# A change to a kernel

A Trainium2 kernel in raw Bass. Each change is traced through the code before it is run; then its result is given, and at the end why.

## The inputs

From the reference program:

~~~python
kernel_name = 'mk_conv_seq_d2_conv_nhwc64_r4_99efa2'
~~~

The reference program's inputs, by name, type and shape:

~~~text
x: float32 [4, 64, 64, 16]
L0_conv_g1: float32 [16]
L0_conv_b1: float32 [16]
L0_conv_g2: float32 [16]
L0_conv_b2: float32 [16]
L0_conv_w_te: float32 [16, 32]
L0_conv_b_te: float32 [32]
L0_conv_w_fc: float32 [64, 64]
L0_conv_b_fc: float32 [64]
L0_conv_w_tp: float32 [32, 16]
L0_conv_b_tp: float32 [16]
L0_conv_w_fe: float32 [16, 32]
L0_conv_b_fe: float32 [32]
L0_conv_w_dw: float32 [3, 3, 1, 32]
L0_conv_b_dw: float32 [32]
L0_conv_w_fp: float32 [32, 16]
L0_conv_b_fp: float32 [16]
L1_conv_w_hidden: float32 [16, 192]
L1_conv_w_qkv: float32 [3, 3, 192, 192]
L1_conv_w_out: float32 [64, 16]
L1_conv_ln1_scale: float32 [16]
L1_conv_ln1_bias: float32 [16]
L1_conv_ln2_scale: float32 [64]
L1_conv_ln2_bias: float32 [64]
~~~

## The kernel

This version passes the check below. Parts that the changes do not touch are left out, as marked.

~~~python
from contextlib import ExitStack
import numpy as np
import concourse.bass as bass
from concourse import mybir
F32 = mybir.dt.float32
ACT = mybir.ActivationFunctionType
ALU = mybir.AluOpType
AX = mybir.AxisListType
P = 128
NB, S, C = 4, 64, 16
G2 = NB // 2
H0 = 32
U = S // 2 + 1
S2 = S + 2
HID = 192
CH = HID // 3
SL, NC = 32, 30
TAPS = 9
KH = TAPS * C // 2
UV = U * S
EPS0, EPS1 = 1e-3, 1e-6
NX = 4
NW = S // NX
WJ = NX + 2
KW = WJ * C + WJ
WARM = 6
FPN = 96
def columns(*sizes):
    at, place = 0, {}
    for name, n in sizes:
        place[name] = (at, at + n)
        at += n
    return place, at
FIRST, NFIRST = columns(("f1c", 2 * U), ("f1s", 2 * U), ("mask", 2 * NB), ("sign", 1))
MORE, NMORE = columns(("dre", S), ("dim", S), ("selre", S), ("selim", S), ("ev", 2 * S), ("e2re", P), ("e2im", P), ("ident", P),
                      ("dq", P), ("inv", P), ("mean", 2 * C))
TAPC, NTAPC = columns(("tapsel", 3 * NX * KW), ("rep", KW), ("onessel", KW), ("one1", KW))
HALVES = [[(t, C * (t % 4), 0, C) for t in range(4 * hf, 4 * hf + 4)] + [(8, 4 * C, 8 * hf, 8)] for hf in range(2)]
HW = 2 * KH - C
VECS = "b_te b1 g1 b_fc g2 b2 b_dw ln2_scale ln2_bias ln1_scale ln1_bias".split()
WTS, NWTS = columns(("teT", NB * C), ("te", H0), ("fc", 4 * H0), ("fc2", 4 * H0), ("vecs", len(VECS)), ("tp", 2 * C), ("fe", H0),
                    ("bfe", H0), ("dw9", H0), ("wfp", FPN), ("wo", 2 * C), ("b_tp", C), ("b_fp", C), ("hid", 2 * (HW + 2 * KH)))
def constants():
    first, more, taps = np.zeros((P, NFIRST)), np.zeros((P, NMORE)), np.zeros((C, NTAPC))
    def put(name, a):
        for place, k in ((FIRST, first), (MORE, more), (TAPC, taps)):
            if name in place:
                lo, hi = place[name]
                k[:a.shape[0], lo:hi] = a.reshape(a.shape[0], hi - lo)
# ... lines 50 to 95 left out
    def tile(m):
        t = np.zeros((8, 2, 8, 2, 64))
        for q in range(2):
            t[:, q, :, q, :] = m.reshape(64, 8, 8).transpose(2, 1, 0)
        return t.reshape(P, P)
# ... lines 101 to 104 left out
    for dy in range(3):
        for dx in range(3):
# ... lines 107 to 111 left out
    put("rep", np.concatenate([np.tile(np.eye(C), (1, WJ)), np.zeros((C, WJ))], 1))
# ... lines 113 to 120 left out
def laid_out(i):
    w = np.zeros((P, NWTS), np.float32)
    def put(name, a, row=0, at=0):
        lo = WTS[name][0] + at
        w[row:row + a.shape[0], lo:lo + a.shape[1]] = a
# ... lines 126 to 132 left out
    for n, v in enumerate(VECS):
        a = i[("L1_conv_" if v.startswith("ln") else "L0_conv_") + v]
        put("vecs", np.tile(a, copies.get(v, 1))[:, None], at=n)
# ... lines 136 to 143 left out
    put("b_tp", np.broadcast_to(i["L0_conv_b_tp"], (P, C)))
    put("b_fp", np.broadcast_to(i["L0_conv_b_fp"], (P, C)))
    for q in range(2):
        hid = i["L1_conv_w_hidden"][:, 96 * q:96 * q + 96].T
        put("hid", hid, at=(HW + 2 * KH) * q + KH - C)
        for hf in range(2):
            put("hid", hid[:, 8 * hf:8 * hf + 8], at=(HW + 2 * KH) * q + HW + KH * hf + KH - 8)
    wq = i["L1_conv_w_qkv"].transpose(2, 1, 0, 3).reshape(2, HID // 2, TAPS * HID).transpose(1, 0, 2)
    return w, np.ascontiguousarray(wq)
def two_blocks(nc, x, weights, wqkv, first, more, taps, ones_rows, out):
    with ExitStack() as ctx:
        def sb(name, shape):
            return ctx.enter_context(nc.sbuf_tensor(name, shape, F32))
        def sem(name):
            return ctx.enter_context(nc.semaphore(name))
        bank = [ctx.enter_context(nc.psum_tensor(f"bank{i}", [P, 512], F32)) for i in range(8)]
        padded = nc.dram_tensor("padded", (C, NB, S2, S2), F32, kind="Internal").ap()
        kf, km, kt, wt = sb("kf", [P, NFIRST]), sb("km", [P, NMORE]), sb("kt", [C, NTAPC]), sb("wt", [P, NWTS])
        def const(name, rows=P):
            for place, k in ((FIRST, kf), (MORE, km), (TAPC, kt), (WTS, wt)):
                if name in place:
                    lo, hi = place[name]
                    return k[0:min(rows, k.shape[0]), lo:hi]
        def vec(name, rows=P):
            n = WTS["vecs"][0] + VECS.index(name)
            return wt[0:rows, n:n + 1]
        xt = sb("xt", [P, G2, S, C])
        x1 = sb("x1", [P, G2, S, C])
        x2 = sb("x2", [P, G2, S, C])
        xc = sb("xc", [P, G2, S, C])
        sq = sb("sq", [P, G2, S, C])
        zp = sb("zp", [P, G2, S2, C])
        st = sb("st", [P, G2, 4, S])
        spec = sb("spec", [P, 2 * UV])
        f1 = spec[:, 0:UV].rearrange("p (u b c) -> p u b c", u=U, b=NB)
        hc = spec[:, UV:2 * UV]
        tr = sb("tr", [P, G2, 8, 2, S])
        UW = S * S2
        arena = sb("arena", [P, 4 * UW])
        sp = arena[:, 0:UV]
        gl = arena[:, 2176:2176 + 4096].rearrange("p (i b n) -> p i b n", i=2, b=NB)
        ht = arena[:, 6272:6272 + 4096].rearrange("p (u n) -> p u n", u=S)
        yy = arena[:, 10368:10368 + 4096].rearrange("p (j q r x) -> p j q r x", j=8, q=4, r=2)
        uw = arena[:, 0:NW * NB * S2].rearrange("p (t b y) -> p t b y", t=NW, b=NB)
        gd = arena[:, 4224:4224 + NW * NB * S].rearrange("p (t b y) -> p t b y", t=NW, b=NB)
        ui = arena[0:KH, :].rearrange("p (i h x y) -> p i h x y", i=2, h=2, x=S)
        smix = sb("smix", [P, 2 * NB])
        wmix1 = sb("wmix1", [P, NB, 2, 2 * H0])
        hb = sb("hb", [H0, 2])
# ... lines 193 to 195 left out
        wfe = sb("wfe", [KW, H0])
        wdw = sb("wdw", [KW, 3, NX, H0])
        wq = sb("wq", [HID // 2, 2, TAPS, HID])
        wc = sb("wc", [KH, 2, HID])
        wo1 = sb("wo1", [P, 2 * C])
        wo2 = sb("wo2", [P, 2 * C])
        eps = sb("eps", [P, 2 + 8])
        tile = sb("tile", [KH, 2, 2, 4, P])
        qk = sb("qk", [P, 2, 2, 4, CH])
        kh = sb("kh", [P, 2, 4, 3, SL])
        tp = sb("tp", [P, 2, 2, 4, 2, SL])
# ... lines 207 to 211 left out
        vo = four(zp[:, :, :, :].rearrange("p g x c -> p (g x c)")[:, 0:2048])
        stt = x1[:, :, :, :].rearrange("p g x c -> p (g x c)").rearrange("p (s n) -> p s n", s=8)
        ot = xt
        ld_x0, ld_x1, ld_first, ld_more, ld_taps, ld_w, ld_q, ld_ones, ld_zero = map(
            sem, "ld_x0 ld_x1 ld_first ld_more ld_taps ld_w ld_q ld_ones ld_zero".split())
        ready0 = sem("ready0")
        smix_done, te_mm, dw_w_mm, wc_mm = map(sem, "smix_done te_mm dw_w_mm wc_mm".split())
        fe_ready, mix_ready, wfe_ready, wdw_ready, wc_ready, wo_ready = map(
            sem, "fe_ready mix_ready wfe_ready wdw_ready wc_ready wo_ready".split())
        chain, act_chain = sem("chain"), sem("act_chain")
        centred, squared, var_sum, sd_done, z_done = map(sem, "centred squared var_sum sd_done z_done".split())
        f1_mm, f1_dve, f1_act, f2_mm, f2_ev = map(sem, "f1_mm f1_dve f1_act f2_mm f2_ev".split())
        m1_mm, gelu1, m2_mm, m2_ev, ht_mm, ht_ev = map(sem, "m1_mm gelu1 m2_mm m2_ev ht_mm ht_ev".split())
        i1_mm, i1_dve, i1_act, i2_mm, x1_done = map(sem, "i1_mm i1_dve i1_act i2_mm x1_done".split())
        xb_done, zp_zero, x1b_done, uw_zero = map(sem, "xb_done zp_zero x1b_done uw_zero".split())
        w_mm, w_act, w_dve = sem("w_mm"), sem("w_act"), sem("w_dve")
        dw_mm, gelu2, fp_mm, x2_done = sem("dw_mm"), sem("gelu2"), sem("fp_mm"), sem("x2_done")
        tr_mm, tr_ev = sem("tr_mm"), sem("tr_ev")
        st_dma = [sem(f"st_dma{b}") for b in range(NB)]
        im_ld = [sem("im_ld0"), sem("im_ld1")]
        tiled, qk_mm, qk_ev, v_mm, v_ev = sem("tiled"), sem("qk_mm"), sem("qk_ev"), sem("v_mm"), sem("v_ev")
        f_mm, k_ev, prod, comb, p_mm, p_ev, o_mm, o_ev, osq, vo_done = map(
# ... lines 234 to 237 left out
        def spans(n):
            return slice(512 * n, min(512 * n + 512, UV))
        def f1_evac(copy, j):
            g, c4 = divmod(j, 4)
            src = bank[j][:, 0:4 * 2 * U].rearrange("p (c b u) -> p c b u", c=4, b=2)
            return copy(f1[:, :, 2 * g:2 * g + 2, 4 * c4:4 * c4 + 4].rearrange("p u b c -> p c b u"), src)
        def w_evac(copy, j):
            g, t4 = divmod(j, 4)
            src = bank[t4][0:WJ * C, :].rearrange("p (t b y) -> p t b y", t=4, b=2)
            return copy(uw[0:WJ * C, 4 * t4:4 * t4 + 4, 2 * g:2 * g + 2, 1:S + 1], src)
        def gd_of(j):
            g, t4 = divmod(j, 4)
            return gd[:, 4 * t4:4 * t4 + 4, 2 * g:2 * g + 2, :]
        @block.sync
        def _(sp_):
            xin = x.rearrange("(g b) y x c -> g (b y) x c", g=G2)
            sp_.dma_start(xt[:, 0], xin[0]).then_inc(ld_x0, 16)
            sp_.dma_start(xt[:, 1], xin[1]).then_inc(ld_x1, 16)
            sp_.dma_start(km[:, :], more).then_inc(ld_more, 16)
            sp_.dma_start(wq[:, :, :, :].rearrange("p q t n -> p q (t n)"), wqkv).then_inc(ld_q, 16)
            sp_.wait_ge(m2_mm, 5)
            sp_.dma_start(uw[WJ * C:KW, :, :, :].rearrange("p t b y -> p (t b y)"), ones_rows).then_inc(ld_ones, 16)
            n = (S - 1) * S2 + S
            for b in range(NB):
                g, b2 = divmod(b, 2)
                sp_.wait_ge(ld_zero, 32)
                sp_.wait_ge(tr_ev, 2 * (g + 1))
                for xx in range(8):
                    dst = padded[:, b, 1 + xx:1 + xx + 57:8, 1:S + 1]
                    sp_.dma_start(dst, tr[C * xx:C * xx + C, g, :, b2, :]).then_inc(st_dma[b], 16)
                if b >= 2:
                    sp_.wait_ge(tiled, 8 * (b - 1))
                sp_.wait_ge(st_dma[b], 16 * 8)
                if b == 1:
                    sp_.wait_ge(fp_mm, 8)
                for hf in range(2):
                    for t, row, c0, n_c in HALVES[hf]:
                        dx, dy = divmod(t, 3)
                        src = padded[c0:c0 + n_c, b].rearrange("c x y -> c (x y)")[:, dx * S2 + dy:dx * S2 + dy + n]
                        sp_.dma_start(ui[row:row + n_c, 1 - b % 2, hf].rearrange("p x y -> p (x y)")[:, 0:n], src).then_inc(im_ld[b % 2], 16)
            ov = out.rearrange("(g b) y x c -> g (b y) x c", g=G2)
            for u in range(8):
                g, q = divmod(u, 4)
                sp_.wait_ge(out_add, u + 1)
                sp_.dma_start(ov[g, 32 * q:32 * q + 32], ot[32 * q:32 * q + 32, g]).then_inc(out_st, 16)
            sp_.wait_ge(out_st, 16 * 8)
        @block.gpsimd
        def _(pool):
            pool.memset(eps[:, 0:1], EPS0).then_inc(ready0, 1)
            pool.memset(eps[:, 1:2], EPS1).then_inc(ready0, 1)
            pool.memset(tr[:, :, :, :, :], 0.0).then_inc(ready0, 1)
            pool.memset(ht[:, U:S, :], 0.0).then_inc(ready0, 1)
            pool.memset(zp[:, :, 0:S2:S2 - 1, :], 0.0).then_inc(zp_zero, 1)
            pool.wait_ge(ld_first, 16)
            pool.wait_ge(ld_w, 16)
            pool.tensor_scalar(smix[:, :], const("mask"), vec("g1"), None, ALU.mult).then_inc(smix_done, 1)
            pool.wait_ge(ready0, 4)
            zrow = tr[:, :, :, :, :].rearrange("p g x b y -> p (g x b y)")
            flat = padded.rearrange("c b x y -> (c b x y)")
            for lo in (0, P * 2048):
                n = min(P * 2048, C * NB * S2 * S2 - lo)
                if lo:
                    pool.wait_ge(ld_zero, 16)
                pool.dma_start(flat[lo:lo + n].rearrange("(p n) -> p n", p=P), zrow[:, 0:n // P]).then_inc(ld_zero, 16)
            def per_channel(name):
                return const(name).rearrange("p (a c) -> p a c", a=1).broadcast_to([P, S, C])
            for g in range(G2):
                pool.wait_ge(centred, g + 1)
                pool.tensor_tensor(xt[:, g], xt[:, g], per_channel("b_tp"), ALU.add).then_inc(xb_done, 1)
            pool.wait_ge(m2_mm, 5)
            pool.memset(uw[0:WJ * C, :, :, 0:S2:S2 - 1], 0.0).then_inc(uw_zero, 1)
            for g in range(G2):
                pool.wait_ge(centred, G2 + g + 1)
                pool.tensor_tensor(x1[:, g], x1[:, g], per_channel("b_fp"), ALU.add).then_inc(x1b_done, 1)
            def times_v(m):
                u, k = divmod(m, 4)
                pool.wait_ge(o_ev, m + 1)
                if u >= 2:
                    pool.wait_ge(r_mm, u - 1)
                pool.tensor_tensor(vo[:, u % 2, k, :], vs[:, u % 2, k, :], os_[:, u % 2, k, :], ALU.mult).then_inc(vo_done, 1)
            for m in range(32):
                pool.wait_ge(prod, m + 1)
                if m >= 2:
                    pool.wait_ge(p_mm, m - 1)
                t, o = tp[:, m % 2], pr[:, m % 2]
                pool.tensor_tensor(o[:, :, 0, 0:NC], t[:, 0, :, 0, 0:NC], t[:, 0, :, 1, 0:NC], ALU.subtract)
                pool.tensor_tensor(o[:, :, 1, 0:NC], t[:, 1, :, 0, 0:NC], t[:, 1, :, 1, 0:NC], ALU.add)
                pool.tensor_copy(o[:, :, :, NC:SL], t[:, 0, :, :, NC:SL]).then_inc(comb, 1)
                if m >= 1:
                    times_v(m - 1)
            times_v(31)
        @block.scalar
        def _(act):
            act.dma_start(kf[:, :], first).then_inc(ld_first, 16)
            act.dma_start(wt[:, :], weights).then_inc(ld_w, 16)
            act.dma_start(kt[:, :], taps).then_inc(ld_taps, 16)
            tables = []
            def load_table(func):
                act.activation(eps[:, 2 + len(tables):3 + len(tables)], eps[:, 0:1], func)
                tables.append(func)
            def square(k, g):
                act.wait_ge(centred, 2 * k + g + 1)
                act.activation(sq[:, g], xc[:, g], ACT.Square).then_inc(squared, 1)
            def deviation(k, g):
                act.wait_ge(var_sum, 2 * k + g + 1)
                act.activation(st[:, g, 2, :], st[:, g, 1, :], ACT.Sqrt, bias=eps[:, k // 2:k // 2 + 1], scale=1.0 / C).then_inc(sd_done, 1)
# ... lines 344 to 349 left out
            act.activation(feg[:, :], const("fe", C), ACT.Copy, scale=vec("g2", C)).then_inc(fe_ready, 1)
            act.activation(brep[:, :], const("onessel", C), ACT.Copy, scale=vec("b2", C)).then_inc(fe_ready, 1)
            deviation(0, 0)
            deviation(0, 1)
            act.activation(wo1[:, :], const("wo"), ACT.Copy, scale=vec("ln2_scale")).then_inc(wo_ready, 1)
            act.activation(wo2[:, :], const("wo"), ACT.Copy, scale=vec("ln2_bias")).then_inc(wo_ready, 1)
            act.wait_ge(ld_first, 16)
            act.activation(wmix2[:, :], const("tp"), ACT.Copy, scale=const("sign")).then_inc(mix_ready, 1)
            act.wait_ge(smix_done, 1)
            act.wait_ge(te_mm, 1)
            for b in range(NB):
                for s in range(2):
                    act.activation(wmix1[:, b, s, :], bank[7][:, 0:2 * H0], ACT.Copy,
                                   scale=smix[:, NB * s + b:NB * s + b + 1]).then_inc(mix_ready, 1)
            act.activation(hb[:, 0:1], bank[7][0:H0, 64:65], ACT.Identity, bias=vec("b_te", H0)).then_inc(act_chain, 1)
            act.wait_ge(act_chain, 1)
            act.activation(hb[:, 1:2], hb[:, 0:1], ACT.Copy, scale=float(S * S)).then_inc(mix_ready, 1)
            for j in range(1, 8, 2):
                act.wait_ge(f1_mm, j + 1)
                f1_evac(act.copy, j).then_inc(f1_act, 1)
            load_table(ACT.Gelu)
            for n in range(5):
                w = spans(n).stop - spans(n).start
                for b in range(NB):
                    act.wait_ge(m1_mm, NB * n + b + 1)
                    if n >= 2:
                        act.wait_ge(m2_mm, n - 1)
                    act.activation(gl[:, n % 2, b, 0:w], bank[4 + b][:, 0:w], ACT.Gelu, bias=vec("b_fc")).then_inc(gelu1, 1)
            load_table(ACT.Sqrt)
            for j in (1, 3, 4, 5, 6, 7):
                act.wait_ge(i1_mm, j + 1)
                act.copy(yy[:, j].rearrange("p q r x -> p (q r x)"), bank[j % 4][:, :]).then_inc(i1_act, 1)
            square(1, 0)
            deviation(1, 0)
            for j in range(4):
                act.wait_ge(w_mm, j + 1)
                if j == 0:
                    act.wait_ge(m2_mm, 5)
                w_evac(act.copy, j).then_inc(w_act, 1)
            square(1, 1)
            deviation(1, 1)
            for g in range(G2):
# ... lines 392 to 394 left out
                    act.activation(gd_of(j), bank[4 + j % 4][:, :].rearrange("p (t b y) -> p t b y", t=4, b=2),
                                   ACT.Gelu, bias=vec("b_dw")).then_inc(gelu2, 1)
                load_table(ACT.Sqrt)
                if g == 1:
                    act.wait_ge(wc_mm, 1)
                    act.copy(wc[:, :, :].rearrange("p h n -> p (h n)"), bank[2][0:KH, 0:2 * HID]).then_inc(wc_ready, 1)
                square(2, g)
                deviation(2, g)
            for n in range(32 + 7):
                if n < 32:
# ... lines 405 to 411 left out
                    if u >= 2:
                        act.wait_ge(c_mm, u - 1)
                        act.wait_ge(vo_done, 4 * u - 4)
                    act.copy(vs[:, u % 2, k, :], bank[2][:, 0:256]).then_inc(v_ev, 1)
                m = n - 2
                if 0 <= m < 32:
# ... lines 418 to 447 left out
        def _(dve):
            done = [0]
            def link(ins_):
                ins_.then_inc(chain, 1)
                done[0] += 1
                dve.wait_ge(chain, done[0])
            def bc(a):
                return a.rearrange("p (x a) -> p x a", a=1).broadcast_to([P, S, C])
            def centre(g, src):
                link(dve.tensor_reduce(out=st[:, g, 0, :], in_=src[:, g], axis=AX.X, op=ALU.add))
                dve.scalar_tensor_tensor(out=xc[:, g], in0=bc(st[:, g, 0, :]), scalar=-1.0 / C, in1=src[:, g],
                                         op0=ALU.mult, op1=ALU.add).then_inc(centred, 1)
            def normalise(k, g, dst):
                dve.wait_ge(squared, 2 * k + g + 1)
                dve.tensor_reduce(out=st[:, g, 1, :], in_=sq[:, g], axis=AX.X, op=ALU.add).then_inc(var_sum, 1)
                dve.wait_ge(sd_done, 2 * k + g + 1)
                link(dve.reciprocal(st[:, g, 3, :], st[:, g, 2, :]))
                dve.tensor_tensor(dst, xc[:, g], bc(st[:, g, 3, :]), ALU.mult).then_inc(z_done, 1)
# ... lines 466 to 491 left out
            dve.tensor_tensor(wdw[:, :, :, :].rearrange("p a b h -> p (a b) h"), bank[6][0:KW, 0:384].rearrange("p (a h) -> p a h", h=H0),
                              wfe[:, :].rearrange("p (a h) -> p a h", a=1).broadcast_to([KW, 3 * NX, H0]), ALU.mult).then_inc(wdw_ready, 1)
            for g in range(G2):
                dve.wait_ge(xb_done, g + 1)
# ... lines 496 to 507 left out
            for j in range(4, 8):
                dve.wait_ge(w_mm, j + 1)
                w_evac(dve.tensor_copy, j).then_inc(w_dve, 1)
            for g in range(G2):
                dve.wait_ge(x1b_done, g + 1)
                for j in range(4 * g, 4 * g + 4):
                    t4 = j % 4
                    tx = lambda a: a[:, g, 16 * t4:16 * t4 + 16, :].rearrange("p (t x) c -> p t (x c)", t=4)
                    dve.wait_ge(fp_mm, j + 1)
                    dve.tensor_tensor(tx(x2), bank[j][:, 0:4 * FPN].rearrange("p (t n) -> p t n", t=4)[:, :, 0:NX * C],
                                      tx(x1), ALU.add).then_inc(x2_done, 1)
                dve.wait_ge(x2_done, 4 * g + 4)
                centre(g, x2)
                normalise(2, g, xc[:, g])
                if g == 0:
                    dve.wait_ge(ld_zero, 32)
                for i in range(2):
                    dve.wait_ge(tr_mm, 2 * g + i + 1)
                    dve.tensor_scalar(tr[:, g, 4 * i:4 * i + 4], bank[2 * g + i][:, :].rearrange("p (t b y) -> p t b y", t=4, b=2),
                                      vec("ln1_scale"), vec("ln1_bias"), ALU.mult, ALU.add).then_inc(tr_ev, 1)
            def gather(n):
                u, k = divmod(n, 4)
                b, yh = divmod(u, 2)
                if n % 8 == 0:
                    dve.wait_ge(im_ld[b % 2], 16 * 10 * (b // 2 + 1))
                if n >= 2:
                    dve.wait_ge(v_mm, n - 1)
                for hf in range(2):
                    src = ui[:, 1 - b % 2, hf, 16 * k:16 * k + 16, 32 * yh:32 * yh + 32].rearrange("p x (t y) -> p t x y", t=2)
                    o = dve.tensor_copy(tile[:, n % 2, hf].rearrange("p (t h) (x y) -> p t (h x) y", t=2, x=8), src)
                o.then_inc(tiled, 1)
            gather(0)
            for n in range(32 + 9):
# ... lines 541 to 581 left out
        def _(pe):
            mm = pe.matmul
            def keep_warm(times):
                for _ in range(times):
                    mm(bank[6][:, :], ht[:, U:U + 2, :].rearrange("p u n -> p (u n)"), ht[:, U + 2:U + 10, :].rearrange("p u n -> p (u n)"),
                       start=True, stop=True)
            pe.wait_ge(ready0, 4)
            keep_warm(WARM)
            pe.wait_ge(ld_w, 16)
            fc = const("fc", H0).rearrange("h (r n) -> h r n", r=2)
            for r in range(2):
                mm(bank[7][64 * r:64 * r + 64, 0:2 * H0], const("teT", H0), fc[:, r, :], start=True, stop=True)
            mm(bank[7][0:H0, 64:65], const("te", C), vec("b1", C), start=True, stop=True).then_inc(te_mm, 1)
            def depthwise_weights():
                pe.wait_ge(ld_taps, 16)
                for i in range(3 * NX):
                    lo = TAPC["tapsel"][0] + KW * i
                    mm(bank[6][0:KW, H0 * i:H0 * i + H0], kt[0:TAPS, lo:lo + KW], const("dw9", TAPS), start=True, stop=True)
                pe.wait_ge(fe_ready, 2)
                mm(bank[6][0:KW, 384:384 + H0], const("rep", C), feg[:, :], start=True, stop=False)
                mm(bank[6][0:KW, 384:384 + H0], brep[:, :], const("fe", C), start=False, stop=False)
                mm(bank[6][0:KW, 384:384 + H0], const("one1", 1), const("bfe", 1), start=False, stop=True).then_inc(dw_w_mm, 1)
            def conv_weights():
                pe.wait_ge(ld_q, 16)
                pe.wait_ge(x2_done, 4)
                for hf in range(2):
                    for i, (t, row, _, n_c) in enumerate(HALVES[hf]):
                        for q in range(2):
                            lo = WTS["hid"][0] + (HW + 2 * KH) * q + (KH - C - row if n_c == C else HW + KH * hf)
                            last = mm(bank[2][0:KH, HID * hf:HID * hf + HID], wt[0:HID // 2, lo:lo + KH], wq[:, q, t, :],
                                      start=(i + q == 0), stop=(i == 4 and q == 1))
                last.then_inc(wc_mm, 1)
            pe.wait_ge(ld_first, 16)
            for j in range(8):
                g, c4 = divmod(j, 4)
                if j == 4:
                    keep_warm(1)
                if j == 7:
                    pe.wait_ge(mix_ready, 10)
                pe.wait_ge(z_done, g + 1)
                for c in range(4):
                    for r, name in enumerate(("f1c", "f1s")):
                        last = mm(bank[j][64 * r:64 * r + 64, 2 * U * c:2 * U * (c + 1)], sq[:, g, :, 4 * c4 + c], const(name),
                                  start=True, stop=True)
                last.then_inc(f1_mm, 1)
            pe.wait_ge(ld_more, 16)
            pe.wait_ge(f1_act, 4)
            pe.wait_ge(f1_dve, 4)
# ... lines 630 to 635 left out
            def ht_step(m):
                pe.wait_ge(m2_ev, m + 1)
                if m >= 2:
                    pe.wait_ge(ht_ev, m - 1)
                for u in range(8 * m, min(8 * m + 8, U)):
                    for r, name in enumerate(("selre", "selim")):
                        last = mm(bank[2 + m % 2][64 * r:64 * r + 64, S * (u % 8):S * (u % 8) + S],
                                  hc[:, S * u:S * u + S], const(name), start=True, stop=True)
                last.then_inc(ht_mm, 1)
            def mix2(n):
                w = spans(n).stop - spans(n).start
                pe.wait_ge(gelu1, NB * n + NB)
                if n >= 2:
                    pe.wait_ge(m2_ev, n - 1)
                for b in range(NB):
                    last = mm(bank[n % 2][H0 * b:H0 * b + H0, 0:w], wmix2[:, :], gl[:, n % 2, b, 0:w], start=True, stop=True)
                last.then_inc(m2_mm, 1)
            for n in range(5):
                w = spans(n).stop - spans(n).start
                pe.wait_ge(f2_ev, 5 if n == 0 else n + 1)
                for b in range(NB):
                    if n >= 1:
                        pe.wait_ge(gelu1, NB * (n - 1) + b + 1)
                    if n == 0:
                        mm(bank[4 + b][:, 0:1], const("fc2", H0), hb[:, 1:2], start=True, stop=True)
                    mm(bank[4 + b][:, 0:w], wmix1[:, b].rearrange("p s n -> p (s n)"), sp[:, spans(n)],
                       start=(n > 0), stop=True, skip_group_check=(n == 0)).then_inc(m1_mm, 1)
                if n >= 1:
                    mix2(n - 1)
# ... lines 665 to 668 left out
            ht_step(4)
            depthwise_weights()
            pe.wait_ge(ht_ev, 5)
            pe.wait_ge(ready0, 4)
            for g in range(G2):
                for j in range(4 * g, 4 * g + 4):
                    for c in range(4):
# ... lines 676 to 681 left out
                for j in range(2 * g, 2 * g + 2):
                    cols = slice(32 * (j % 2), 32 * (j % 2) + 32)
                    if j == 2:
                        pe.wait_ge(wdw_ready, 1)
                    for r, name in enumerate(("e2re", "e2im")):
                        src = yy[:, 4 * g:4 * g + 4, :, r, cols].rearrange("p j q x -> p (j q) x")
                        last = mm(bank[4 + j][:, :], const(name), src, start=(r == 0), stop=(r == 1))
                    last.then_inc(i2_mm, 1)
            def windows(g):
                pe.wait_ge(z_done, G2 + g + 1)
                for t4 in range(4):
                    if g == 1:
                        pe.wait_ge(w_act, t4 + 1)
                    for t in range(4):
                        x0 = NX * (4 * t4 + t)
                        last = pe.transpose(bank[t4][0:WJ * C, P * t:P * t + P], zp[:, g, x0:x0 + WJ, :].rearrange("p x c -> p (x c)"),
                                            const("ident"))
                    last.then_inc(w_mm, 1)
            def depthwise(j):
                g, t4 = divmod(j, 4)
                if g == 0:
                    pe.wait_ge(w_act, t4 + 1)
                    pe.wait_ge(x1_done, 4)
                else:
                    pe.wait_ge(w_dve, t4 + 1)
                    pe.wait_ge(gelu2, j - 3)
                for dy in range(3):
                    last = mm(bank[4 + t4][:, :], wdw[:, dy].rearrange("p x h -> p (x h)"), uw[0:KW, 4 * t4:4 * t4 + 4, 2 * g:2 * g + 2, dy:dy + S],
                              start=(dy == 0), stop=(dy == 2))
                last.then_inc(dw_mm, 1)
            def project(j):
                g, t4 = divmod(j, 4)
                pe.wait_ge(gelu2, j + 1)
                if g == 0:
                    pe.wait_ge(w_dve, t4 + 1)
                for t in range(4):
                    last = mm(bank[j][:, FPN * t:FPN * (t + 1)], gd[:, 4 * t4 + t, 2 * g:2 * g + 2, :].rearrange("p b y -> p (b y)"),
                              const("wfp"), start=True, stop=True)
                last.then_inc(fp_mm, 1)
            def channel_major(g):
                pe.wait_ge(z_done, 2 * G2 + g + 1)
                if g == 1:
                    pe.wait_ge(wc_ready, 1)
                for i in range(2):
                    for t in range(4):
                        x0 = 8 * (4 * i + t)
                        last = pe.transpose(bank[2 * g + i][:, P * t:P * t + P], xc[:, g, x0:x0 + 8, :].rearrange("p x c -> p (x c)"), const("ident"))
                    last.then_inc(tr_mm, 1)
            pe.wait_ge(i1_act, 6)
            windows(0)
            pe.wait_ge(uw_zero, 1)
            pe.wait_ge(ld_ones, 16)
            for j in range(4):
                depthwise(j)
# ... lines 736 to 741 left out
            channel_major(0)
            for j in range(4, 8):
                project(j)
            conv_weights()
            channel_major(1)
            pe.wait_ge(tr_ev, 4)
            pe.wait_ge(x2_done, 8)
            pe.wait_ge(wo_ready, 2)
            for n in range(32 + 9):
                if n < 32:
                    u, k = divmod(n, 4)
                    b, yh = divmod(u, 2)
                    pe.wait_ge(tiled, n + 1)
                    if n >= 2:
                        pe.wait_ge(qk_ev, n - 1)
                    for t in range(4):
                        for hf in range(2):
                            last = mm(bank[n % 2][:, P * t:P * t + P], tile[:, n % 2, hf, t, :], wc[:, hf, 0:2 * CH],
                                      start=(hf == 0), stop=(hf == 1))
                    last.then_inc(qk_mm, 1)
                    if n >= 1:
                        pe.wait_ge(v_ev, n)
                    for hf in range(2):
                        for h in range(2):
                            src = tile[:, n % 2, hf, h::2, :]
                            last = mm(bank[2][64 * h:64 * h + 64, 0:256], wc[:, hf, 2 * CH:3 * CH], src, start=(hf == 0), stop=(hf == 1))
                    last.then_inc(v_mm, 1)
                m = n - 2
                if 0 <= m < 32:
# ... lines 771 to 818 left out
_INS = ['x', 'L0_conv_g1', 'L0_conv_b1', 'L0_conv_g2', 'L0_conv_b2', 'L0_conv_w_te', 'L0_conv_b_te', 'L0_conv_w_fc',
# ... lines 820 to 822 left out
def kernel(**inputs):
# ... lines 824 to 827 left out
    w, wq = laid_out(given)
    first, more, taps, ones = constants()
    arrays = {"x": np.ascontiguousarray(given["x"]), "weights": w, "w_qkv": wq, "first": first, "more": more, "taps": taps, "ones_rows": ones}
    args = [nc.dram_tensor(name, a.shape, F32, kind="ExternalInput").ap() for name, a in arrays.items()]
    out = nc.dram_tensor("out", (NB, S, S, C), F32, kind="ExternalOutput").ap()
# ... lines 833 to 836 left out
~~~

## The check

Each version is built for the chip and then run in the instruction-level simulator with its race detector on. The run must end, and the outputs must be finite and agree with the reference within bounds. A version can fail by a data race, a semaphore race, a deadlock, NaN or inf, wrong values, a read of memory that it has not written, or a refusal by the build. The simulator fills memory that was never written with NaN and refuses most reads of bytes that still belong to an earlier tile.

## Change 1, to the kernel above

~~~diff
--- before.py
+++ after.py
@@ -2,7 +2,7 @@
 import numpy as np
 import concourse.bass as bass
 from concourse import mybir
-F32 = mybir.dt.float32
+F32, BF16 = mybir.dt.float32, mybir.dt.bfloat16
 ACT = mybir.ActivationFunctionType
 ALU = mybir.AluOpType
 AX = mybir.AxisListType
@@ -16,7 +16,8 @@
 CH = HID // 3
 SL, NC = 32, 30
 TAPS = 9
-KH = TAPS * C // 2
+SLOTS = 8 + 2
+FULL = P // C
 UV = U * S
 EPS0, EPS1 = 1e-3, 1e-6
 NX = 4
@@ -35,11 +36,10 @@
 MORE, NMORE = columns(("dre", S), ("dim", S), ("selre", S), ("selim", S), ("ev", 2 * S), ("e2re", P), ("e2im", P), ("ident", P),
                       ("dq", P), ("inv", P), ("mean", 2 * C))
 TAPC, NTAPC = columns(("tapsel", 3 * NX * KW), ("rep", KW), ("onessel", KW), ("one1", KW))
-HALVES = [[(t, C * (t % 4), 0, C) for t in range(4 * hf, 4 * hf + 4)] + [(8, 4 * C, 8 * hf, 8)] for hf in range(2)]
-HW = 2 * KH - C
+SPLIT = [(0, 0), (0, 1), (0, 2), (1, 0), (1, 1), (1, 2), (2, 0), (2, 1)]
 VECS = "b_te b1 g1 b_fc g2 b2 b_dw ln2_scale ln2_bias ln1_scale ln1_bias".split()
 WTS, NWTS = columns(("teT", NB * C), ("te", H0), ("fc", 4 * H0), ("fc2", 4 * H0), ("vecs", len(VECS)), ("tp", 2 * C), ("fe", H0),
-                    ("bfe", H0), ("dw9", H0), ("wfp", FPN), ("wo", 2 * C), ("b_tp", C), ("b_fp", C), ("hid", 2 * (HW + 2 * KH)))
+                    ("bfe", H0), ("dw9", H0), ("wfp", FPN), ("wo", 2 * C), ("b_tp", C), ("b_fp", C), ("hid", 2 * H0))
 def constants():
     first, more, taps = np.zeros((P, NFIRST)), np.zeros((P, NMORE)), np.zeros((C, NTAPC))
     def put(name, a):
@@ -144,20 +144,18 @@
     put("b_tp", np.broadcast_to(i["L0_conv_b_tp"], (P, C)))
     put("b_fp", np.broadcast_to(i["L0_conv_b_fp"], (P, C)))
     for q in range(2):
-        hid = i["L1_conv_w_hidden"][:, 96 * q:96 * q + 96].T
-        put("hid", hid, at=(HW + 2 * KH) * q + KH - C)
-        for hf in range(2):
-            put("hid", hid[:, 8 * hf:8 * hf + 8], at=(HW + 2 * KH) * q + HW + KH * hf + KH - 8)
+        put("hid", i["L1_conv_w_hidden"][:, 96 * q:96 * q + 96].T, at=H0 * q)
     wq = i["L1_conv_w_qkv"].transpose(2, 1, 0, 3).reshape(2, HID // 2, TAPS * HID).transpose(1, 0, 2)
     return w, np.ascontiguousarray(wq)
 def two_blocks(nc, x, weights, wqkv, first, more, taps, ones_rows, out):
     with ExitStack() as ctx:
-        def sb(name, shape):
-            return ctx.enter_context(nc.sbuf_tensor(name, shape, F32))
+        def sb(name, shape, dtype=F32):
+            return ctx.enter_context(nc.sbuf_tensor(name, shape, dtype))
         def sem(name):
             return ctx.enter_context(nc.semaphore(name))
         bank = [ctx.enter_context(nc.psum_tensor(f"bank{i}", [P, 512], F32)) for i in range(8)]
-        padded = nc.dram_tensor("padded", (C, NB, S2, S2), F32, kind="Internal").ap()
+        padded = nc.dram_tensor("padded", (C, NB, SLOTS, 8 * S2), F32, kind="Internal").ap()
+        parts = nc.dram_tensor("parts", (C, NB, 3, 8 * 8 * S2), BF16, kind="Internal").ap()
         kf, km, kt, wt = sb("kf", [P, NFIRST]), sb("km", [P, NMORE]), sb("kt", [C, NTAPC]), sb("wt", [P, NWTS])
         def const(name, rows=P):
             for place, k in ((FIRST, kf), (MORE, km), (TAPC, kt), (WTS, wt)):
@@ -177,7 +175,7 @@
         spec = sb("spec", [P, 2 * UV])
         f1 = spec[:, 0:UV].rearrange("p (u b c) -> p u b c", u=U, b=NB)
         hc = spec[:, UV:2 * UV]
-        tr = sb("tr", [P, G2, 8, 2, S])
+        tr = sb("tr", [P, G2, 2, 10, S2])
         UW = S * S2
         arena = sb("arena", [P, 4 * UW])
         sp = arena[:, 0:UV]
@@ -186,7 +184,8 @@
         yy = arena[:, 10368:10368 + 4096].rearrange("p (j q r x) -> p j q r x", j=8, q=4, r=2)
         uw = arena[:, 0:NW * NB * S2].rearrange("p (t b y) -> p t b y", t=NW, b=NB)
         gd = arena[:, 4224:4224 + NW * NB * S].rearrange("p (t b y) -> p t b y", t=NW, b=NB)
-        ui = arena[0:KH, :].rearrange("p (i h x y) -> p i h x y", i=2, h=2, x=S)
+        ui = arena[:, :].rearrange("p (i z n) -> p i z n", i=2, z=2)[:, :, 0, :].rearrange("p i (x t y) -> p i x t y", x=8, t=8)
+        ui9 = arena[:, 3 * UW:4 * UW].bitcast(BF16).rearrange("p (i x t y) -> p i x t y", i=2, x=8, t=8)
         smix = sb("smix", [P, 2 * NB])
         wmix1 = sb("wmix1", [P, NB, 2, 2 * H0])
         hb = sb("hb", [H0, 2])
@@ -196,11 +195,17 @@
         wfe = sb("wfe", [KW, H0])
         wdw = sb("wdw", [KW, 3, NX, H0])
         wq = sb("wq", [HID // 2, 2, TAPS, HID])
-        wc = sb("wc", [KH, 2, HID])
+        wfold = x2[:, 0, :, :].rearrange("p x c -> p (x c)")[:, 0:2 * HID]
+        w9 = sb("w9", [C, 2, HID])
+        w9s = sb("w9s", [C, 3, HID], BF16)
+        wc = sb("wc", [P, HID])
+        wc9 = sb("wc9", [P, HID], BF16)
+        tr9 = sb("tr9", [P, 2, 3, 10, S2], BF16)
         wo1 = sb("wo1", [P, 2 * C])
         wo2 = sb("wo2", [P, 2 * C])
         eps = sb("eps", [P, 2 + 8])
-        tile = sb("tile", [KH, 2, 2, 4, P])
+        tile = sb("tile", [P, 2, 4, P])
+        tile9 = sb("tile9", [P, 2, 4, P], BF16)
         qk = sb("qk", [P, 2, 2, 4, CH])
         kh = sb("kh", [P, 2, 4, 3, SL])
         tp = sb("tp", [P, 2, 2, 4, 2, SL])
@@ -212,13 +217,13 @@
         vo = four(zp[:, :, :, :].rearrange("p g x c -> p (g x c)")[:, 0:2048])
         stt = x1[:, :, :, :].rearrange("p g x c -> p (g x c)").rearrange("p (s n) -> p s n", s=8)
         ot = xt
-        ld_x0, ld_x1, ld_first, ld_more, ld_taps, ld_w, ld_q, ld_ones, ld_zero = map(
-            sem, "ld_x0 ld_x1 ld_first ld_more ld_taps ld_w ld_q ld_ones ld_zero".split())
-        ready0 = sem("ready0")
-        smix_done, te_mm, dw_w_mm, wc_mm = map(sem, "smix_done te_mm dw_w_mm wc_mm".split())
-        fe_ready, mix_ready, wfe_ready, wdw_ready, wc_ready, wo_ready = map(
-            sem, "fe_ready mix_ready wfe_ready wdw_ready wc_ready wo_ready".split())
-        chain, act_chain = sem("chain"), sem("act_chain")
+        ld_x0, ld_x1, ld_first, ld_more, ld_taps, ld_w, ld_q, ld_ones = map(
+            sem, "ld_x0 ld_x1 ld_first ld_more ld_taps ld_w ld_q ld_ones".split())
+        ready0, zero9, tr_zero = sem("ready0"), sem("zero9"), sem("tr_zero")
+        smix_done, te_mm, dw_w_mm, wc_mm, wfold_ready, w9_ready, w9_split, wc_ld = map(
+            sem, "smix_done te_mm dw_w_mm wc_mm wfold_ready w9_ready w9_split wc_ld".split())
+        fe_ready, mix_ready, wdw_ready, wo_ready = map(sem, "fe_ready mix_ready wdw_ready wo_ready".split())
+        chain, act_chain, pool_chain = sem("chain"), sem("act_chain"), sem("pool_chain")
         centred, squared, var_sum, sd_done, z_done = map(sem, "centred squared var_sum sd_done z_done".split())
         f1_mm, f1_dve, f1_act, f2_mm, f2_ev = map(sem, "f1_mm f1_dve f1_act f2_mm f2_ev".split())
         m1_mm, gelu1, m2_mm, m2_ev, ht_mm, ht_ev = map(sem, "m1_mm gelu1 m2_mm m2_ev ht_mm ht_ev".split())
@@ -227,7 +232,9 @@
         w_mm, w_act, w_dve = sem("w_mm"), sem("w_act"), sem("w_dve")
         dw_mm, gelu2, fp_mm, x2_done = sem("dw_mm"), sem("gelu2"), sem("fp_mm"), sem("x2_done")
         tr_mm, tr_ev = sem("tr_mm"), sem("tr_ev")
-        st_dma = [sem(f"st_dma{b}") for b in range(NB)]
+        st_dma = [sem(f"st_dma{g}") for g in range(G2)]
+        st9_dma = [sem(f"st9_dma{b}") for b in range(NB)]
+        split_done = sem("split_done")
         im_ld = [sem("im_ld0"), sem("im_ld1")]
         tiled, qk_mm, qk_ev, v_mm, v_ev = sem("tiled"), sem("qk_mm"), sem("qk_ev"), sem("v_mm"), sem("v_ev")
         f_mm, k_ev, prod, comb, p_mm, p_ev, o_mm, o_ev, osq, vo_done = map(
@@ -255,26 +262,44 @@
             sp_.dma_start(xt[:, 1], xin[1]).then_inc(ld_x1, 16)
             sp_.dma_start(km[:, :], more).then_inc(ld_more, 16)
             sp_.dma_start(wq[:, :, :, :].rearrange("p q t n -> p q (t n)"), wqkv).then_inc(ld_q, 16)
+            sp_.wait_ge(wfold_ready, 1)
+            for t in range(FULL):
+                j, e = divmod(t, 2)
+                sp_.dma_start(wc[C * t:C * t + C, :], wfold[32 * j:32 * j + C, HID * e:HID * e + HID]).then_inc(wc_ld, 16)
+            sp_.wait_ge(w9_split, 1)
+            for r, (_, part) in enumerate(SPLIT):
+                sp_.dma_start(wc9[C * r:C * r + C, :], w9s[:, part, :]).then_inc(wc_ld, 16)
             sp_.wait_ge(m2_mm, 5)
             sp_.dma_start(uw[WJ * C:KW, :, :, :].rearrange("p t b y -> p (t b y)"), ones_rows).then_inc(ld_ones, 16)
             n = (S - 1) * S2 + S
             for b in range(NB):
                 g, b2 = divmod(b, 2)
-                sp_.wait_ge(ld_zero, 32)
-                sp_.wait_ge(tr_ev, 2 * (g + 1))
-                for xx in range(8):
-                    dst = padded[:, b, 1 + xx:1 + xx + 57:8, 1:S + 1]
-                    sp_.dma_start(dst, tr[C * xx:C * xx + C, g, :, b2, :]).then_inc(st_dma[b], 16)
+                if b2 == 0:
+                    sp_.wait_ge(tr_ev, 2 * (g + 1))
+                    for s in range(SLOTS):
+                        lane, t0 = (s - 1) % 8, 1 + (s - 1) // 8
+                        src = tr[C * lane:C * lane + C, g].rearrange("p b t y -> p b (t y)")[:, :, S2 * t0:S2 * (t0 + 8)]
+                        sp_.dma_start(padded[:, 2 * g:2 * g + 2, s, :], src).then_inc(st_dma[g], 16)
+                sp_.wait_ge(split_done, b + 1)
+                for s in range(2, SLOTS):
+                    lane, t0 = (s - 1) % 8, 1 + (s - 1) // 8
+                    src = tr9[C * lane:C * lane + C, b2].rearrange("p i t y -> p i (t y)")[:, :, S2 * t0:S2 * (t0 + 8)]
+                    sp_.dma_start(parts[:, b, :, 8 * S2 * (s - 2):8 * S2 * (s - 1)], src).then_inc(st9_dma[b], 16)
                 if b >= 2:
                     sp_.wait_ge(tiled, 8 * (b - 1))
-                sp_.wait_ge(st_dma[b], 16 * 8)
+                sp_.wait_ge(st_dma[g], 16 * SLOTS)
                 if b == 1:
                     sp_.wait_ge(fp_mm, 8)
-                for hf in range(2):
-                    for t, row, c0, n_c in HALVES[hf]:
-                        dx, dy = divmod(t, 3)
-                        src = padded[c0:c0 + n_c, b].rearrange("c x y -> c (x y)")[:, dx * S2 + dy:dx * S2 + dy + n]
-                        sp_.dma_start(ui[row:row + n_c, 1 - b % 2, hf].rearrange("p x y -> p (x y)")[:, 0:n], src).then_inc(im_ld[b % 2], 16)
+                for t in range(FULL):
+                    dx, dy = divmod(t, 3)
+                    src = padded[:, b].rearrange("c s n -> c (s n)")[:, 8 * S2 * dx + dy:8 * S2 * dx + dy + n]
+                    dst = ui[C * t:C * t + C, 1 - b % 2].rearrange("p x t y -> p (x t y)")[:, 0:n]
+                    sp_.dma_start(dst, src).then_inc(im_ld[b % 2], 16)
+                sp_.wait_ge(st9_dma[b], 16 * 8)
+                for r, (part, _) in enumerate(SPLIT):
+                    src = parts[:, b, part, 2:2 + n]
+                    dst = ui9[C * r:C * r + C, 1 - b % 2].rearrange("p x t y -> p (x t y)")[:, 0:n]
+                    sp_.dma_start(dst, src).then_inc(im_ld[b % 2], 16)
             ov = out.rearrange("(g b) y x c -> g (b y) x c", g=G2)
             for u in range(8):
                 g, q = divmod(u, 4)
@@ -285,22 +310,27 @@
         def _(pool):
             pool.memset(eps[:, 0:1], EPS0).then_inc(ready0, 1)
             pool.memset(eps[:, 1:2], EPS1).then_inc(ready0, 1)
-            pool.memset(tr[:, :, :, :, :], 0.0).then_inc(ready0, 1)
             pool.memset(ht[:, U:S, :], 0.0).then_inc(ready0, 1)
             pool.memset(zp[:, :, 0:S2:S2 - 1, :], 0.0).then_inc(zp_zero, 1)
             pool.wait_ge(ld_first, 16)
             pool.wait_ge(ld_w, 16)
             pool.tensor_scalar(smix[:, :], const("mask"), vec("g1"), None, ALU.mult).then_inc(smix_done, 1)
-            pool.wait_ge(ready0, 4)
-            zrow = tr[:, :, :, :, :].rearrange("p g x b y -> p (g x b y)")
-            flat = padded.rearrange("c b x y -> (c b x y)")
-            for lo in (0, P * 2048):
-                n = min(P * 2048, C * NB * S2 * S2 - lo)
-                if lo:
-                    pool.wait_ge(ld_zero, 16)
-                pool.dma_start(flat[lo:lo + n].rearrange("(p n) -> p n", p=P), zrow[:, 0:n // P]).then_inc(ld_zero, 16)
+            pool.memset(tr[:, :, :, :, :], 0.0).then_inc(tr_zero, 1)
+            pool.memset(tr9[:, :, :, :, :], 0.0).then_inc(zero9, 1)
             def per_channel(name):
                 return const(name).rearrange("p (a c) -> p a c", a=1).broadcast_to([P, S, C])
+            pool_links = [0]
+            def pool_link(ins_):
+                ins_.then_inc(pool_chain, 1)
+                pool_links[0] += 1
+                pool.wait_ge(pool_chain, pool_links[0])
+            def split(left, a, part, signal):
+                pool_link(pool.tensor_copy(part[0], a))
+                pool_link(pool.tensor_tensor(left, a, part[0], ALU.subtract))
+                pool_link(pool.tensor_copy(part[1], left))
+                pool.tensor_tensor(part[2], left, part[1], ALU.subtract).then_inc(signal, 1)
+            pool.wait_ge(w9_ready, 1)
+            split(w9[:, 1, :], w9[:, 0, :], [w9s[:, i, :] for i in range(3)], w9_split)
             for g in range(G2):
                 pool.wait_ge(centred, g + 1)
                 pool.tensor_tensor(xt[:, g], xt[:, g], per_channel("b_tp"), ALU.add).then_inc(xb_done, 1)
@@ -309,6 +339,16 @@
             for g in range(G2):
                 pool.wait_ge(centred, G2 + g + 1)
                 pool.tensor_tensor(x1[:, g], x1[:, g], per_channel("b_fp"), ALU.add).then_inc(x1b_done, 1)
+            for b in range(NB):
+                g, b2 = divmod(b, 2)
+                if b2 == 0:
+                    pool.wait_ge(tr_ev, 2 * (g + 1))
+                if b == 0:
+                    pool.wait_ge(zero9, 1)
+                if b >= 2:
+                    pool.wait_ge(st9_dma[b - 2], 16 * 8)
+                left = sq[:, g, H0 * b2:H0 * b2 + H0, :].rearrange("p x c -> p (x c)").rearrange("p (t y) -> p t y", t=8)
+                split(left, tr[:, g, b2, 1:9, 1:S + 1], [tr9[:, b2, i, 1:9, 1:S + 1] for i in range(3)], split_done)
             def times_v(m):
                 u, k = divmod(m, 4)
                 pool.wait_ge(o_ev, m + 1)
@@ -367,6 +407,10 @@
             for j in range(1, 8, 2):
                 act.wait_ge(f1_mm, j + 1)
                 f1_evac(act.copy, j).then_inc(f1_act, 1)
+                if j == 3:
+                    act.wait_ge(wc_mm, 1)
+                    act.copy(w9[:, 0, :], bank[5][0:C, 0:HID]).then_inc(w9_ready, 1)
+                    act.copy(wfold[:, :], bank[6][:, 0:2 * HID]).then_inc(wfold_ready, 1)
             load_table(ACT.Gelu)
             for n in range(5):
                 w = spans(n).stop - spans(n).start
@@ -395,9 +439,6 @@
                     act.activation(gd_of(j), bank[4 + j % 4][:, :].rearrange("p (t b y) -> p t b y", t=4, b=2),
                                    ACT.Gelu, bias=vec("b_dw")).then_inc(gelu2, 1)
                 load_table(ACT.Sqrt)
-                if g == 1:
-                    act.wait_ge(wc_mm, 1)
-                    act.copy(wc[:, :, :].rearrange("p h n -> p (h n)"), bank[2][0:KH, 0:2 * HID]).then_inc(wc_ready, 1)
                 square(2, g)
                 deviation(2, g)
             for n in range(32 + 7):
@@ -508,6 +549,7 @@
             for j in range(4, 8):
                 dve.wait_ge(w_mm, j + 1)
                 w_evac(dve.tensor_copy, j).then_inc(w_dve, 1)
+            dve.wait_ge(wc_ld, 16 * (FULL + len(SPLIT)))
             for g in range(G2):
                 dve.wait_ge(x1b_done, g + 1)
                 for j in range(4 * g, 4 * g + 4):
@@ -520,21 +562,22 @@
                 centre(g, x2)
                 normalise(2, g, xc[:, g])
                 if g == 0:
-                    dve.wait_ge(ld_zero, 32)
+                    dve.wait_ge(tr_zero, 1)
                 for i in range(2):
                     dve.wait_ge(tr_mm, 2 * g + i + 1)
-                    dve.tensor_scalar(tr[:, g, 4 * i:4 * i + 4], bank[2 * g + i][:, :].rearrange("p (t b y) -> p t b y", t=4, b=2),
+                    dve.tensor_scalar(tr[:, g, :, 1 + 4 * i:5 + 4 * i, 1:S + 1], bank[2 * g + i][:, :].rearrange("p (t b y) -> p b t y", t=4, b=2),
                                       vec("ln1_scale"), vec("ln1_bias"), ALU.mult, ALU.add).then_inc(tr_ev, 1)
             def gather(n):
                 u, k = divmod(n, 4)
                 b, yh = divmod(u, 2)
                 if n % 8 == 0:
-                    dve.wait_ge(im_ld[b % 2], 16 * 10 * (b // 2 + 1))
+                    dve.wait_ge(im_ld[b % 2], 16 * (FULL + len(SPLIT)) * (b // 2 + 1))
                 if n >= 2:
                     dve.wait_ge(v_mm, n - 1)
-                for hf in range(2):
-                    src = ui[:, 1 - b % 2, hf, 16 * k:16 * k + 16, 32 * yh:32 * yh + 32].rearrange("p x (t y) -> p t x y", t=2)
-                    o = dve.tensor_copy(tile[:, n % 2, hf].rearrange("p (t h) (x y) -> p t (h x) y", t=2, x=8), src)
+                for dst, src in ((tile, ui), (tile9, ui9)):
+                    for h in range(2):
+                        a = src[:, 1 - b % 2, :, 2 * k + h, 32 * yh:32 * yh + 32].rearrange("p x (t y) -> p t x y", t=2)
+                        o = dve.tensor_copy(dst[:, n % 2, h::2].rearrange("p t (x y) -> p t x y", x=8), a)
                 o.then_inc(tiled, 1)
             gather(0)
             for n in range(32 + 9):
@@ -585,7 +628,7 @@
                 for _ in range(times):
                     mm(bank[6][:, :], ht[:, U:U + 2, :].rearrange("p u n -> p (u n)"), ht[:, U + 2:U + 10, :].rearrange("p u n -> p (u n)"),
                        start=True, stop=True)
-            pe.wait_ge(ready0, 4)
+            pe.wait_ge(ready0, 3)
             keep_warm(WARM)
             pe.wait_ge(ld_w, 16)
             fc = const("fc", H0).rearrange("h (r n) -> h r n", r=2)
@@ -603,19 +646,23 @@
                 mm(bank[6][0:KW, 384:384 + H0], const("one1", 1), const("bfe", 1), start=False, stop=True).then_inc(dw_w_mm, 1)
             def conv_weights():
                 pe.wait_ge(ld_q, 16)
-                pe.wait_ge(x2_done, 4)
-                for hf in range(2):
-                    for i, (t, row, _, n_c) in enumerate(HALVES[hf]):
-                        for q in range(2):
-                            lo = WTS["hid"][0] + (HW + 2 * KH) * q + (KH - C - row if n_c == C else HW + KH * hf)
-                            last = mm(bank[2][0:KH, HID * hf:HID * hf + HID], wt[0:HID // 2, lo:lo + KH], wq[:, q, t, :],
-                                      start=(i + q == 0), stop=(i == 4 and q == 1))
+                hid = const("hid", HID // 2).rearrange("p (q n) -> p q n", q=2)
+                for j in range(4):
+                    for q in range(2):
+                        mm(bank[6][32 * j:32 * j + 32, 0:2 * HID], hid[:, q, :], wq[:, q, 2 * j:2 * j + 2, :].rearrange("p t n -> p (t n)"),
+                           start=(q == 0), stop=(q == 1))
+                for q in range(2):
+                    last = mm(bank[5][0:32, 0:HID], hid[:, q, :], wq[:, q, FULL, :], start=(q == 0), stop=(q == 1))
                 last.then_inc(wc_mm, 1)
             pe.wait_ge(ld_first, 16)
             for j in range(8):
                 g, c4 = divmod(j, 4)
                 if j == 4:
-                    keep_warm(1)
+                    conv_weights()
+                if j == 5:
+                    pe.wait_ge(w9_ready, 1)
+                if j == 6:
+                    pe.wait_ge(wfold_ready, 1)
                 if j == 7:
                     pe.wait_ge(mix_ready, 10)
                 pe.wait_ge(z_done, g + 1)
@@ -669,7 +716,7 @@
             ht_step(4)
             depthwise_weights()
             pe.wait_ge(ht_ev, 5)
-            pe.wait_ge(ready0, 4)
+            pe.wait_ge(ready0, 3)
             for g in range(G2):
                 for j in range(4 * g, 4 * g + 4):
                     for c in range(4):
@@ -720,8 +767,6 @@
                 last.then_inc(fp_mm, 1)
             def channel_major(g):
                 pe.wait_ge(z_done, 2 * G2 + g + 1)
-                if g == 1:
-                    pe.wait_ge(wc_ready, 1)
                 for i in range(2):
                     for t in range(4):
                         x0 = 8 * (4 * i + t)
@@ -742,11 +787,11 @@
             channel_major(0)
             for j in range(4, 8):
                 project(j)
-            conv_weights()
             channel_major(1)
             pe.wait_ge(tr_ev, 4)
             pe.wait_ge(x2_done, 8)
             pe.wait_ge(wo_ready, 2)
+            pe.wait_ge(wc_ld, 16 * (FULL + len(SPLIT)))
             for n in range(32 + 9):
                 if n < 32:
                     u, k = divmod(n, 4)
@@ -755,16 +800,14 @@
                     if n >= 2:
                         pe.wait_ge(qk_ev, n - 1)
                     for t in range(4):
-                        for hf in range(2):
-                            last = mm(bank[n % 2][:, P * t:P * t + P], tile[:, n % 2, hf, t, :], wc[:, hf, 0:2 * CH],
-                                      start=(hf == 0), stop=(hf == 1))
+                        mm(bank[n % 2][:, P * t:P * t + P], tile[:, n % 2, t, :], wc[:, 0:2 * CH], start=True, stop=False)
+                        last = mm(bank[n % 2][:, P * t:P * t + P], tile9[:, n % 2, t, :], wc9[:, 0:2 * CH], start=False, stop=True)
                     last.then_inc(qk_mm, 1)
                     if n >= 1:
                         pe.wait_ge(v_ev, n)
-                    for hf in range(2):
+                    for i, (w, a) in enumerate(((wc, tile), (wc9, tile9))):
                         for h in range(2):
-                            src = tile[:, n % 2, hf, h::2, :]
-                            last = mm(bank[2][64 * h:64 * h + 64, 0:256], wc[:, hf, 2 * CH:3 * CH], src, start=(hf == 0), stop=(hf == 1))
+                            last = mm(bank[2][64 * h:64 * h + 64, 0:256], w[:, 2 * CH:3 * CH], a[:, n % 2, h::2, :], start=(i == 0), stop=(i == 1))
                     last.then_inc(v_mm, 1)
                 m = n - 2
                 if 0 <= m < 32:
~~~

### Trace

1. The diff, in order.
   - Constants: `BF16`, `SLOTS = 10`, `FULL = 8` and `SPLIT` (8 pairs) arrive. `KH`, `HALVES` and `HW` go. `hid` shrinks to 64 columns.
   - DRAM: `padded` becomes (16,4,10,528), and `parts` (16,4,3,4224) in bf16 is new.
   - SBUF: `tr`, `ui`, `tile` and `wc` are reshaped. `ui9`, `wfold` (in `x2`), `w9`, `w9s`, `wc9`, `tr9` and `tile9` are new.
   - Semaphores: `tr_zero`, `zero9`, `wfold_ready`, `w9_ready`, `w9_split`, `wc_ld`, `pool_chain`, `split_done` and `st9_dma` are new. `ld_zero`, `wfe_ready` and `wc_ready` go.
   - Sync: weight copies, slot stores, parts stores, 16 loads per image.
   - Pool: memsets without the zero DMAs, then `split` for weights and images.
   - ACT: evacuates banks 5 and 6 at j == 3.
   - DVE: waits `wc_ld`; new `tr` write and `gather`.
   - PE: `conv_weights` at j == 4, `ready0` waits lowered to 3, mixed fp32 and bf16 products.

2. Does SBUF still hold it? Bytes per partition:
   - five x-like tensors 40960, `zp` 8448, `st` 2048, `spec` 16896, `tr` 10560, `arena` 67584: 146496.
   - `kf` 564, `km` 4224, `kt` 6120, `wt` 2860: 160264.
   - `smix` 32, `wmix1` 2048, `hb` 8, `wfe` 128, `wdw` 1536, `wq` 13824: 177840.
   - `w9` 1536, `w9s` 1152, `wc` 768, `wc9` 384, `tr9` 7920: 189600.
   - `wo1`/`wo2` 256, `eps` 40, `tile` 4096, `tile9` 2048, `qk` 4096, `kh` 3072, `tp` 4096: 207304.

   The limit is about 208 KiB, leaving about 5,500. `pr` as indexed needs 2·4·2·32·4 = 2048, and the small `wmix2`, `feg` and `brep` about 664, so about 2,800 remain. The other declarations are left out. The visible total fits, narrowly.

3. Are the early PSUM banks safe? `conv_weights` runs after j = 3, writing bank 6 rows 32j..32j+31 over 384 columns and bank 5 rows 0..31. `start=(q == 0)` clears only the written quadrant, so the four groups do not erase each other. PE then fills bank 4. Bank 5 waits `w9_ready` and bank 6 waits `wfold_ready`. ACT reaches `wc_mm` after evacuating j = 3, which needs `f1_mm` 4, already given. No cycle, and no PE write meets an ACT read. `wfold` reads all 128 rows of bank 6, and 4·32 rows are written. Closed.

4. Is `x2` free as scratch? ACT writes `wfold`, and sync copies it after `wfold_ready`. Row 32j, column 192e holds tap 2j+e, and `wc` row 16t receives tap t. The DVE waits `wc_ld` 16·16 = 256 before its first printed `x2` write. The weight copies are 8 + 8 DMAs, exactly 256, and both waits ask for the full count. PE waits for it too. Closed.

5. Does the Pool `split` read what it has just written? Each of its first three operations is followed by a `pool_chain` wait, and the fourth signals. In the weight case `w9` row 0 comes from ACT under `w9_ready`, and row 1 is `left`. All operands are SBUF, legal for GpSimd, which the Trainium skill's PSUM page bars only from PSUM. Closed.

6. Do the slots reproduce the padded image? Slot s holds padded rows s + 8k.
   - s = 0: lane 7, `t0` = 0; block 0 is the zero border and block 1 is x = 7.
   - s = 4: lane 3, `t0` = 1, x = 3, 11 and so on.
   - s = 9: lane 0, `t0` = 2, x = 8..56 and then block 9, zero.

   A load for (dx,dy) starts at 528·dx+dy and has n = 63·66+64 = 4222 elements. The extreme end is 1056+2+4222 = 5280 = 10·528, exactly in bounds. For the bf16 tap, parts slots 2..9 are read over [2, 4224). Both match dx = dy = 2. The two unwritten tail elements are y = 64 and 65, which `gather` never reads. Closed.

7. Who zeroes the borders? `tr` is memset under `tr_zero`, and DVE waits for it before the interior writes. Sync reads only after `tr_ev`. `tr9` is memset under `zero9`, waited before the first split. The removed zero DMAs are not needed because every slot is stored whole, 10 stores per pair. Closed.

8. Are the `tr9` buffers reused safely, and without a cycle? b = 2 waits `st9_dma[0]` at 128 = 8 stores; b = 3 waits `st9_dma[1]`. Sync issues the b = 1 parts stores before its `fp_mm` 8 wait, and the b = 2 and b = 3 parts stores before their `tiled` waits (8 and 16). Pool can therefore finish all four splits before it enters the `comb` loop. No cycle.

9. Does the new arena layout overlap live data? `ui` half 0 is 0..4223 and half 1 is 8448..12671. `ui9` halves are 12672..14783 and 14784..16895. `uw` and `gd` end at 8320. Image 0 uses only the second halves; image 1 waits `fp_mm` 8. `ht` and `yy` belong to stages before `tr_ev`. Image 2 waits `tiled` 8, covering gathers 0..7. Closed.

10. Can `im_ld` be met early? Each image adds 16·16 = 256, and the waits are for 256 and 512. Image 2 loads start only after gather 7, so after the wait for 256. Likewise `st_dma[g]` is awaited at its final 160. The DMA page's warning about partial counts does not bite. Closed.

11. Is `left` in `sq` free? `sq[:, g]` was last reduced by DVE before `z_done`, `tr_mm` and `tr_ev`, for which Pool waits. b2 takes rows 0..31 or 32..63, 512 floats as (8,64). A later attention user of `sq` behind `comb` would be ordered after Pool. The placement of `vs` and `os_` is in left-out lines and stays unknown.

12. Do `gather` and the matmuls agree? The source is (2,8,16) for block 2k+h, and the destination `h::2` is (2,128): same order as before. At n = 0 k = 0 gives blocks 0 and 1; n = 18 has b = 2, yh = 0, k = 2, blocks 4 and 5; n = 31 gives blocks 6 and 7, y 32..63. `tile9` is reused after `v_mm` n-1. The two products accumulate in fp32 PSUM; K is 128 for both. In v, the starts for h = 0 and h = 1 lie in different quadrants. `SPLIT` omits only the smallest product (2,2), so precision remains near fp32.

13. Do the lowered counts match? `ready0` now has three increments (two `eps`, one `ht`), and printed PE waits ask for 3. An ACT wait on it may lie in left-out lines 344 to 349. `wfe_ready` has no printed use.

14. No fault appears in the printed lines. The riskiest new access is `wfold` inside `x2`, closed by `dve.wait_ge(wc_ld, 16 * (FULL + len(SPLIT)))`. Residual doubt rests on SBUF space, the `bitcast`, and the unseen homes of `vs` and `os_`. The forecast is a pass.

Verdict before the run: it passes the check (chance of passing: 77 in 100).

### Result

The version passed the check.

## Why change 1 passed

A near version failed with a data race:

~~~text
PsumBankConflict: PSUM bank conflict (core 0): PE WRITE(bank7) and the earlier Activation READ(bank7) both use PSUM bank 7, partitions 0-31, and nothing orders them: the earlier instruction is Activation instruction #22 and engine PE is only synchronized with Activation instructions through #9.
Prior Instruction I-567 : ACT Activation out=[dt.float32@hb_set:[[2, 32], [1, 1]]] in=[dt.float32@bank7_set+64:[[512, 32], [1, 1]], dt.float32@wt_set+352:[[715, 32], [1, 1]], 1, 0] func=ActivationFunctionType.Identity  update:S[act_chain]++1
[cut]
~~~

From that version to this one:

~~~diff
--- before.py
+++ after.py
@@ -410,5 +410,5 @@
                 if j == 3:
                     act.wait_ge(wc_mm, 1)
-                    act.copy(w9[:, 0, :], bank[7][0:C, P:P + HID]).then_inc(w9_ready, 1)
+                    act.copy(w9[:, 0, :], bank[5][0:C, 0:HID]).then_inc(w9_ready, 1)
                     act.copy(wfold[:, :], bank[6][:, 0:2 * HID]).then_inc(wfold_ready, 1)
             load_table(ACT.Gelu)
@@ -653,5 +653,5 @@
                            start=(q == 0), stop=(q == 1))
                 for q in range(2):
-                    last = mm(bank[7][0:32, P:P + HID], hid[:, q, :], wq[:, q, FULL, :], start=(q == 0), stop=(q == 1))
+                    last = mm(bank[5][0:32, 0:HID], hid[:, q, :], wq[:, q, FULL, :], start=(q == 0), stop=(q == 1))
                 last.then_inc(wc_mm, 1)
             pe.wait_ge(ld_first, 16)
@@ -660,9 +660,10 @@
                 if j == 4:
                     conv_weights()
+                if j == 5:
+                    pe.wait_ge(w9_ready, 1)
                 if j == 6:
                     pe.wait_ge(wfold_ready, 1)
                 if j == 7:
                     pe.wait_ge(mix_ready, 10)
-                    pe.wait_ge(w9_ready, 1)
                 pe.wait_ge(z_done, g + 1)
                 for c in range(4):
~~~

The easiest place to break was the PSUM bank taking the tap-8 weight product. `conv_weights()` runs at `j == 4`, before PE reaches `pe.wait_ge(mix_ready, 10)` at `j == 7`. At that point ACT may still be reading bank 7: the eight `wmix1` copies read columns 0..63, and the `hb[:, 0:1]` activation reads column 64.

The near version wrote `bank[7][0:32, P:P + HID]`. Columns 128..319 miss those bytes but share the bank and partitions 0-31. The message names ACT's Identity read `bank7_set+64` into `hb_set` and a PE write of bank 7. It does not print the PE instruction; that it is the tap-8 matmul is likely, since this is the line that differs. PE knew ACT only through #9, and the read is #22.

This version writes `bank[5][0:32, 0:HID]`, which no printed earlier instruction uses. ACT's copy waits for `wc_mm`. PE's next bank-5 write, at `j == 5`, waits for `w9_ready`. Bank 6 is closed by `wfold_ready` at `j == 6`.

The deciding rule is in the message and the Trainium skill's PSUM page: two engines on one bank and quadrant need ordering, even at disjoint columns. That page says the chip raises an error and reads can come back wrong; the near version on a chip is not run.

The trace in hindsight. Step 3 decided it: bank 5 waits `w9_ready`, bank 6 waits `wfold_ready`, and there is no cycle. It never names bank 7, the bank ACT was still reading, so the danger behind the choice of bank 5 stays unsaid. Step 14 ranks `wfold` in `x2` as riskiest instead.

The printed sum of 207304 bytes recounts, as do the 256 of `wc_ld` and the slot bound 5280. That bound is for dx = dy = 2, which is read from `parts`; the printed loads from `padded` stop at tap 7 and end at 5279.

Step 2's 664 bytes for `wmix2`, `feg` and `brep` follow from the widths of the constants copied into them (32, 32 and 102 floats); their declarations are left out. Steps 11 and 13 leave left-out lines open (`vs`, `os_`, an ACT wait on `ready0`). The pass settles, for the build and simulator, the space, the `bitcast` and those placements. It shows nothing about a chip.

To carry over. When a matmul group is moved earlier into a borrowed PSUM bank, list every other engine's pending reads and writes of that whole bank and quadrant, disjoint columns included, and find the wait that precedes the new write.
